# A change to a kernel

A Trainium2 kernel in Tile for eight cores. Each change is traced through the code before it is run; then its result is given, and at the end why.

## The inputs

From the reference program:

~~~python
kernel_name = 'mk_vit_tower_d1_tok_img1024_r4_202159'
~~~

The reference program's inputs, by name, type and shape, before any split over the cores:

~~~text
x: bfloat16 [64, 3, 96, 96]
L0_tok_ln1_g: bfloat16 [768]
L0_tok_ln1_b: bfloat16 [768]
L0_tok_W_proj: bfloat16 [768, 256]
L0_tok_b_proj: bfloat16 [256]
L0_tok_ln2_g: bfloat16 [256]
L0_tok_ln2_b: bfloat16 [256]
L0_tok_cls_token: bfloat16 [1, 1, 256]
L0_tok_pos_emb: bfloat16 [1, 37, 256]
L0_attn_Wq: bfloat16 [256, 256]
L0_attn_bq: bfloat16 [256]
L0_attn_Wk: bfloat16 [256, 256]
L0_attn_bk: bfloat16 [256]
L0_attn_Wv: bfloat16 [256, 256]
L0_attn_bv: bfloat16 [256]
L0_ffn_router_w: bfloat16 [256, 8]
L0_ffn_router_b: bfloat16 [8]
L0_ffn_w1: bfloat16 [8, 256, 1024]
L0_ffn_b1: bfloat16 [8, 1024]
L0_ffn_w2: bfloat16 [8, 1024, 256]
L0_ffn_b2: bfloat16 [8, 256]
L0_ffn_ln_g: bfloat16 [256]
L0_ffn_ln_b: bfloat16 [256]
~~~

## The kernel

This version passes the check below.

~~~python
from concourse import mybir
import concourse.bass as bass
from concourse.libnrt import PhysicalAddress
from concourse.replica_groups import get_dma_mask_from_physical, logical_to_physical_core_id
BF = mybir.dt.bfloat16
F16 = mybir.dt.float16
F32 = mybir.dt.float32
U32 = mybir.dt.uint32
AF = mybir.ActivationFunctionType
ALU = mybir.AluOpType
AX = mybir.AxisListType
ALLC = ("core_a", "core_b", "hbm")
G = [list(range(8))]
NT = 296
TW = [111, 111, 74]
TO = [0, 111, 222]
CAP = 444
EPS = 1e-5
ORDER = (
    "proj.0 ms0.0 ms1.0 csB ln1.0 rs1.0 ccm t1.0 proj.1 cc z.0 bn1.0 ag1.0 ln2.0 rs2.0 u.0 ms0.1 pbm ms1.1 proj.2 pb ln1.1 t1.1 h.0 rs1.1 z.1 bn2.0 bn1.1 "
    "ms0.2 hv.0 ag1.1 Mm ms1.2 ag2.0 t1.2 ln1.2 ln2.1 rs1.2 vm u.1 rs2.1 ln3.0 ha.1 rs3.0 z.2 bn1.2 ag1.2 xn.0 M xp.0 ln2.2 rs2.2 u.2 h.1 um bn2.1 h.2 "
    "ag2.1 xnT.0 ucol bn2.2 tp.0 WvT rwm ln3.1 tT1.0 rs3.1 ag2.2 ln3.2 b1m tT0.0 sc.0 rws rs3.2 xn.1 xp.1 vp.0 b1T xn.2 xp.2 mx.0 rwc xnT.2 xnT.1 p.0 rc.0 "
    "tp.1 v.0 tp.2 tT1.1 pt.0 tT0.1 sc.1 tT0.2 hv.1 tT1.2 sc.2 pT.0 o.0 mx.1 mx.2 p.1 vp.1 vp.2 p.2 h2.0 pt.1 rc.1 v.1 pT.1 v.2 hp.0 bn3.0 pt.2 pT.2 h2T.0 "
    "o.1 o.2 ag3.0 rc.2 lp.0 h2.1 hp.1 hv.2 h2.2 bn3.1 hp.2 ln4.0 bn3.2 rs4.0 h2T.1 ag3.1 h2T.2 ln4.1 lp.1 lg.0 lp.2 ag3.2 nm.0 m8.0 ln4.2 s12.0 rs4.1 mk.0 "
    "rs4.2 lg.1 lg.2 e.0 m8.1 y.0 m8.2 s12.1 e.1 s12.2 mk.1 e.2 mk.2 nm.1 y.1 nm.2 y.2 ge gr gh gl gp XS0 XS1 "
).split()
SPLIT = ('h.1',)
SWAP = ['tT0.0', 'tT0.1', 'tT0.2', 'tT1.0', 'tT1.1', 'tT1.2', 'xnT.2']
def input_shard_spec():
    return {
        "x": (ALLC, None, None, None),
        "L0_ffn_w1": (ALLC, None, None),
        "L0_ffn_b1": (ALLC, None),
        "L0_ffn_w2": (ALLC, None, None),
        "L0_ffn_b2": (ALLC, None),
    }
def kernel(tc, ins, outs):
    nc = tc.nc
    V, S, P, T = nc.vector, nc.scalar, nc.gpsimd, nc.tensor
    out = outs[0]
    ins = {k: v[(slice(None),) * len(v.shape)] for k, v in ins.items()}
    ydr = nc.dram_tensor("ydr", [8 * NT, 256], BF)
    osrc = nc.dram_tensor("osrc", [8 * NT, 256], BF)
    with tc.sbuf_pool(name="cst", bufs=1) as cp, tc.sbuf_pool(name="wk", bufs=1) as wk, \
            tc.sbuf_pool(name="sm", bufs=1) as sm:
        xs = [cp.tile([96, 768], BF, name=f"xs{c}") for c in range(3)]
        W = cp.tile([128, 2, 3, 256], BF, name="W")
        gb = cp.tile([128, 2, 2, 3], BF, name="gb")
        rows = cp.tile([1, 4, 256], BF, name="rows")
        Wq = cp.tile([128, 2, 256], BF, name="Wq")
        Wk = cp.tile([128, 2, 256], BF, name="Wk")
        Wv = cp.tile([128, 2, 256], BF, name="Wv")
        bq = cp.tile([128, 2], BF, name="bq")
        bc = cp.tile([128, 6, 256], BF, name="bc")
        pos = cp.tile([111, 256], BF, name="pos")
        rw = cp.tile([128, 2, 8], BF, name="rw")
        rbb = cp.tile([128, 8], BF, name="rbb")
        w1 = cp.tile([128, 2, 1024], BF, name="w1")
        w2 = cp.tile([128, 8, 256], BF, name="w2")
        b1n = cp.tile([8, 128], BF, name="b1n")
        b2b = cp.tile([128, 256], BF, name="b2b")
        onesb = cp.tile([128, 512], BF, name="onesb")
        idb = cp.tile([128, 128], BF, name="idb")
        idh = cp.tile([128, 128], F16, name="idh")
        idf = cp.tile([128, 128], F32, name="idf")
        zc = cp.tile([128, 1], F32, name="zc")
        osm = cp.tile([128, 111], BF, name="osm")
        PT = wk.tile([128, 6, NT], BF, name="PT")
        SQ = wk.tile([128, 6, NT], BF, name="SQ")
        xw = [wk.tile([96, 6, 128], BF, name=f"xw{c}") for c in range(3)]
        epst = cp.tile([128, 1], F32, name="epst")
        mb = cp.tile([128, 1], F32, name="mb")
        zm = cp.tile([111, 111], BF, name="zm")
        amask = cp.tile([111, 111], BF, name="amask")
        g6 = cp.tile([128, 6], F32, name="g6")
        whi = [wk.tile([128, 257], BF, name=f"whi{c}") for c in range(6)]
        wlo = [wk.tile([128, 256], BF, name=f"wlo{c}") for c in range(6)]
        csB = cp.tile([128, 256], F32, name="csB")
        cc = cp.tile([128, 256], F32, name="cc")
        pb = cp.tile([111, 256], F32, name="pb")
        vals = cp.tile([2, 256], BF, name="vals")
        msk = cp.tile([2, 111], BF, name="msk")
        M = cp.tile([128, 2, 256], F16, name="M")
        ucol = cp.tile([128, 2], F32, name="ucol")
        WvT = cp.tile([128, 2, 256], BF, name="WvT")
        rws = cp.tile([128, 8], F32, name="rws")
        rwc = cp.tile([128, 2, 8], F32, name="rwc")
        b1T = cp.tile([128, 8], F32, name="b1T")
        psA = tc.psum_pool(name="psA", bufs=2)
        pa = psA.__enter__()
        def bank(shape, dt=F32, tag="b"):
            return pa.tile(shape, dt, tag=tag, bufs=1 if tag in ("c0", "wd") else 2, name="bk")
        def warm(pool_tile, n, w=512):
            for _ in range(n):
                T.matmul(pool_tile, onesb[:, 0:128], onesb[:, 0:w], start=True, stop=True)
        xin = ins["x"]
        sy = nc.sync
        KO = (0, 3, 1, 4, 2, 5)
        Wf = W[:].rearrange("p h c e -> p (h c) e")
        gcol = gb[:].rearrange("p a h c -> p a (h c)")
        def xload(eng, c):
            eng.dma_start(out=xs[c][:], in_=xin[:, c, :, :].rearrange("b (q i) w -> b q (i w)", i=8))
        def col(name, j):
            return ins[name].rearrange("(h p c) -> p h c", h=2, c=3)
        ms_ = tc.manual_schedule(engines={mybir.EngineType.PE, mybir.EngineType.Activation, mybir.EngineType.DVE,
                                          mybir.EngineType.Pool, mybir.EngineType.SP})
        ms_.__enter__()
        if True:
            xload(sy, 0)
            S.dma_start(out=W[:], in_=ins["L0_tok_W_proj"].rearrange("(h p c) e -> p h c e", h=2, c=3))
            sy.dma_start(out=gb[:, 0, :, :], in_=col("L0_tok_ln1_g", 0))
            xload(S, 1)
            xload(sy, 2)
            S.preload_act_table_set("natural_log_exp_and_others")
            sy.dma_start(out=gb[:, 1, :, :], in_=col("L0_tok_ln1_b", 1))
            sy.dma_start(out=vals[0:1, :], in_=ins["L0_tok_ln2_b"].unsqueeze(0))
            for b in range(3):
                sy.dma_start(out=pos[b * 37:(b + 1) * 37, :], in_=ins["L0_tok_pos_emb"][0, :, :])
            sy.dma_start(out=bc[:, 0, :], in_=ins["L0_tok_ln2_g"].partition_broadcast(128))
            sy.dma_start(out=Wq[:], in_=ins["L0_attn_Wq"].rearrange("(j p) h -> p j h", j=2))
            sy.dma_start(out=Wk[:], in_=ins["L0_attn_Wk"].rearrange("(j p) h -> p j h", j=2))
            sy.dma_start(out=Wv[:], in_=ins["L0_attn_Wv"].rearrange("(j p) h -> p j h", j=2))
            sy.dma_start(out=w1[:], in_=ins["L0_ffn_w1"][0, :, :].rearrange("(j p) h -> p j h", j=2))
            sy.dma_start(out=w2[:], in_=ins["L0_ffn_w2"][0, :, :].rearrange("(j p) o -> p j o", j=8))
            sy.dma_start(out=b1n[:], in_=ins["L0_ffn_b1"][0, :].rearrange("(j p) -> j p", j=8))
            sy.dma_start(out=bc[:, 2, :], in_=ins["L0_ffn_ln_g"].partition_broadcast(128))
            sy.dma_start(out=bc[:, 3, :], in_=ins["L0_ffn_ln_b"].partition_broadcast(128))
            V.memset(onesb[:], 1.0)
            V.memset(osm[:], 1.0 / 128.0)
            V.memset(zc[:], 0.0)
            V.memset(epst[:], EPS)
            V.memset(PT[:].rearrange("p k (b n) -> p k b n", b=8)[:, :, :, 0:1], 0.0)
            for c in range(6):
                V.memset(whi[c][:, 256:257], 1.0)
            P.affine_select(idb[:], onesb[:, 0:128], [[-1, 128]], ALU.is_equal, 0.0, base=0, channel_multiplier=1)
            P.dma_start(out=rows[:, 0, :], in_=ins["L0_tok_b_proj"].unsqueeze(0))
            P.dma_start(out=vals[1:2, :], in_=ins["L0_tok_cls_token"][0, 0, :].unsqueeze(0))
            P.dma_start(out=bq[:], in_=ins["L0_attn_bq"].rearrange("(j p) -> p j", j=2))
            P.dma_start(out=rw[:], in_=ins["L0_ffn_router_w"].rearrange("(j p) e -> p j e", j=2))
            for b in range(3):
                P.affine_select(mb[:], zc[:] if b == 0 else mb[:], [[0, 1]], ALU.not_equal, -1e4, base=-37 * b, channel_multiplier=1)
            wb = bank([128, 512], tag="wd")
            warm(wb[:], 5)
            pps = []
            def reorder(c):
                V.tensor_copy(xw[c][:].rearrange("p w (i j) -> p w i j", i=8),
                              xs[c][:].rearrange("p (i w j) -> p w i j", i=8, w=6))
            def transp(c):
                pp = bank([128, 6, 96], BF, tag=("c0", "c1", "c1")[c])
                for w in range(6):
                    T.transpose(pp[:, w, :], xw[c][:, w, :], idb[0:96, 0:96])
                pps.append(pp)
            def patch(c, s):
                src = pps[c][:].rearrange("p w (b h s) -> p s b h w", b=8, s=2)[:, s]
                dst = PT[:, s * 3 + c, :].rearrange("p (b n) -> p b n", b=8)[:, :, 1:37].rearrange("p b (h w) -> p b h w", h=6)
                S.copy(dst, src)
            def mkhi(q):
                V.tensor_scalar(whi[q][:, 0:256], Wf[:, q, :], g6[:, q:q + 1], None, ALU.mult)
            def mklo(q):
                V.scalar_tensor_tensor(wlo[q][:], Wf[:, q, :], g6[:, q:q + 1], whi[q][:, 0:256], ALU.mult, ALU.subtract)
            def square(q):
                S.activation(SQ[:, q, :], PT[:, q, :], AF.Square)
            reorder(0)
            V.tensor_copy(idh[:], idb[:])
            V.tensor_copy(idf[:], idb[:])
            transp(0)
            warm(wb[:, 0:256], 5, 256)
            patch(0, 0)
            patch(0, 1)
            V.tensor_copy(g6[:], gb[:, 0, :, :].rearrange("p h c -> p (h c)"))
            mkhi(0)
            mkhi(3)
            reorder(1)
            transp(1)
            warm(wb[:, 0:256], 3, 256)
            square(0)
            patch(1, 0)
            patch(1, 1)
            reorder(2)
            transp(2)
            warm(wb[:, 0:256], 2, 256)
            mkhi(1)
            mkhi(4)
            square(3)
            mkhi(2)
            mkhi(5)
            patch(2, 0)
            patch(2, 1)
            for q in KO:
                mklo(q)
            for q in (1, 4, 2, 5):
                square(q)
            aps = []
            csp = bank([128, 2, 256])
            def proj(t):
                n, o = TW[t], TO[t]
                ap_ = bank([111, 260], tag=f"c{t}")
                for i, q in enumerate(KO):
                    T.matmul(ap_[0:n, 0:257], PT[:, q, o:o + n], whi[q][:], start=(i == 0), stop=False)
                if t == 0:
                    for k in range(6):
                        T.matmul(csp[:, 0, :], gcol[:, 0, k:k + 1].to_broadcast([128, 128]), Wf[:, k, :], start=(k == 0), stop=(k == 5))
                for i, q in enumerate(KO):
                    T.matmul(ap_[0:n, 0:256], PT[:, q, o:o + n], wlo[q][:], start=False, stop=(i == 5))
                for i, q in enumerate(KO):
                    T.matmul(ap_[0:n, 258:259], SQ[:, q, o:o + n], onesb[:, 0:1], start=(i == 0), stop=(i == 5))
                aps.append(ap_)
            proj(0)
            S.mul(csB[:], csp[:, 0, :], -1.0 / 768.0)
            P.dma_start(out=rbb[:], in_=ins["L0_ffn_router_b"].partition_broadcast(128))
            P.dma_start(out=bc[:, 5, :], in_=ins["L0_attn_bv"].partition_broadcast(128))
            P.dma_start(out=b2b[:], in_=ins["L0_ffn_b2"][0, :].partition_broadcast(128))
            V.memset(msk[:], 1.0)
            mk3 = msk[:].rearrange("r (b n) -> r b n", b=3)
            P.affine_select(mk3[:, :, 1:37], mk3[:, :, 1:37], [[0, 3], [0, 36]], ALU.is_equal, 0.0, base=0, channel_multiplier=1)
            P.affine_select(mk3[:, :, 0:1], mk3[:, :, 0:1], [[0, 3], [0, 1]], ALU.is_equal, 0.0, base=-1, channel_multiplier=1)
            P.memset(zm[:], 0.0)
            P.affine_select(amask[:], zm[:], [[-37, 3], [0, 37]], ALU.is_ge, -1e30, base=0, channel_multiplier=1)
            P.affine_select(amask[:], amask[:], [[37, 3], [0, 37]], ALU.is_ge, -1e30, base=36, channel_multiplier=-1)
            P.affine_select(amask[:], amask[:], [[-1, 111]], ALU.not_equal, -1e30, base=0, channel_multiplier=1)
        h2 = [wk.tile([111, 256], F32, name=f"h2{t}") for t in range(3)]
        hb = [wk.tile([111, 256], F32, name=f"hb{t}") for t in range(3)]
        y = [wk.tile([111, 256], BF, name=f"y{t}") for t in range(3)]
        lg = sm.tile([111, 3, 8], F32, name="lg")
        V.memset(lg[:], 0.0)
        m8 = sm.tile([111, 3, 8], F32, name="m8")
        V.memset(m8[:], 0.0)
        xnT = [wk.tile([128, 2, 111], F16, name=f"xnT{t}") for t in range(3)]
        tT = [wk.tile([128, 2, 111], F16, name=f"tT{t}") for t in range(3)]
        def rstd(dst, var, n, mbias=None):
            l = sm.tile([111, 1], F32, tag="lnv", bufs=8, name="lnv")
            S.activation(l[0:n, :], var, AF.Ln, bias=epst[0:n, :])
            S.activation(dst, l[0:n, :], AF.Exp, scale=-0.5, bias=(mbias if mbias is not None else 0.0))
        ops, order = {}, []
        def add(name, eng, dur, deps, fn):
            if name in SWAP:
                eng = "ACT" if eng == "DVE" else "DVE"
            ops[name] = (eng, dur, deps, fn)
            order.append(name)
        def copy(name, out, in_):
            S.copy(out, in_) if ops[name][0] == "ACT" else V.tensor_copy(out, in_)
        def affine(name, out, in_, scale, bias):
            if ops[name][0] == "ACT":
                S.activation(out, in_, AF.Identity, scale=scale, bias=bias)
            else:
                V.tensor_scalar(out, in_, scale, bias, ALU.mult, ALU.add)
        def chain(t):
            n, o = TW[t], TO[t]
            tag = f"c{t}"
            x = {}
            def A(name, eng, dur, deps, fn):
                add(f"{name}.{t}", eng, dur, [q if q in ops else f"{q}.{t}" for q in deps], fn)
            def small(nm, w):
                x[nm] = sm.tile([111, w], F32, name=f"{nm}_{t}")
                return x[nm][0:n, :]
            def big(nm, dt=F32, w=256):
                x[nm] = wk.tile([111, w], dt, name=f"{nm}_{t}")
                return x[nm][0:n, :]
            ms, mv, mv2, mv3 = small("ms", 3), small("mv", 3), small("mv2", 3), small("mv3", 3)
            st, st2, st3, ex = small("st", 6), small("st2", 6), small("st3", 6), small("ex", 3)
            l1, l2, l3, l4, nm = (small(f"l{i}", 1) for i in range(5))
            t1, z, u, h, hv = (big(f"{q}") for q in ("t1", "z", "u", "h", "hv"))
            xn, p, pT, v = big("xn", F16), big("p", F16, 111), big("pT", F16, 111), big("v", F16)
            h2T = wk.tile([128, 2, 111], F32, name=f"h2T_{t}")
            H2, Y = h2[t][0:n, :], y[t][0:n, :]
            ps = {}
            def ln(dst, var):
                return lambda: S.activation(dst, var, AF.Ln, bias=epst[0:n, :])
            def rs(dst, l, mbias=0.0):
                return lambda: S.activation(dst, l, AF.Exp, scale=-0.5, bias=mbias)
            if t:
                A("proj", "PE", 1.95, ["proj." + str(t - 1)], lambda: proj(t))
            A("ms0", "DVE", .13, ["proj"], lambda: V.tensor_scalar(ms[:, 0:1], aps[t][0:n, 256:257], aps[t][0:n, 256:257], 1.0 / 768.0 / 768.0, ALU.mult, ALU.mult))
            A("ms1", "DVE", .07, ["ms0"], lambda: V.scalar_tensor_tensor(ms[:, 1:2], aps[t][0:n, 258:259], 1.0 / 768.0, ms[:, 0:1], ALU.mult, ALU.subtract))
            A("t1", "DVE", .4, ["proj", "csB"], lambda: V.scalar_tensor_tensor(t1, csB[0:n, :], aps[t][0:n, 256:257], aps[t][0:n, 0:256], ALU.mult, ALU.add))
            A("ln1", "ACT", .19, ["ms1"], ln(l1, ms[:, 1:2]))
            A("rs1", "ACT", .1, ["ln1"], rs(ms[:, 2:3], l1))
            if f"z.{t}" in SPLIT:
                A("za", "ACT", .49, ["t1", "rs1"], lambda: S.activation(z, t1, AF.Identity, scale=ms[:, 2:3]))
                A("z", "POOL", .63, ["za", "cc"], lambda: P.tensor_tensor(z, z, cc[0:n, :], ALU.add))
            else:
                A("z", "DVE", .4, ["t1", "rs1", "cc"], lambda: V.scalar_tensor_tensor(z, t1, ms[:, 2:3], cc[0:n, :], ALU.mult, ALU.add))
            A("bn1", "DVE", .335, ["z"], lambda: V.bn_stats(st, z))
            A("ag1", "DVE", .075, ["bn1"], lambda: V.bn_aggr(mv[:, 0:2], st))
            A("ln2", "ACT", .19, ["ag1"], ln(l2, mv[:, 1:2]))
            A("rs2", "ACT", .19, ["ln2"], rs(mv[:, 2:3], l2, mb[0:n, :]))
            A("u", "DVE", .4, ["ag1"], lambda: V.scalar_tensor_tensor(u, z, mv[:, 0:1], bc[0:n, 0, :], ALU.subtract, ALU.mult))
            if f"h.{t}" in SPLIT:
                A("ha", "ACT", .49, ["u", "rs2"], lambda: S.activation(h, u, AF.Identity, scale=mv[:, 2:3]))
                A("h", "POOL", .63, ["ha", "pb"], lambda: P.tensor_tensor(h, h, pb[0:n, :], ALU.add))
            else:
                A("h", "DVE", .4, ["u", "rs2", "pb"], lambda: V.scalar_tensor_tensor(h, u, mv[:, 2:3], pb[0:n, :], ALU.mult, ALU.add))
            A("hv", "POOL", .65, ["h"], lambda: P.tensor_tensor(hv, h, bc[0:n, 5, :], ALU.add))
            A("bn2", "DVE", .335, ["h"], lambda: V.bn_stats(st2, h))
            A("ag2", "DVE", .075, ["bn2"], lambda: V.bn_aggr(mv2[:, 0:2], st2))
            A("ln3", "ACT", .19, ["ag2"], ln(l3, mv2[:, 1:2]))
            A("rs3", "ACT", .1, ["ln3"], rs(mv2[:, 2:3], l3))
            if f"xn.{t}" in SPLIT:
                A("nb", "DVE", .07, ["rs3"], lambda: V.scalar_tensor_tensor(l3, mv2[:, 0:1], -1.0, mv2[:, 2:3], ALU.mult, ALU.mult))
                A("xn", "ACT", .49, ["h", "nb"], lambda: S.activation(xn, h, AF.Identity, scale=mv2[:, 2:3], bias=l3))
            else:
                A("xn", "DVE", .33, ["h", "rs3"], lambda: V.tensor_scalar(xn, h, mv2[:, 0:1], mv2[:, 2:3], ALU.subtract, ALU.mult))
            def f():
                ps["xp"] = bank([128, 2, 112], F16, tag=tag)
                for j in range(2):
                    T.transpose(ps["xp"][:, j, 0:n], xn[:, j * 128:(j + 1) * 128], idh[0:n, 0:n])
            A("xp", "PE", .13, ["xn"], f)
            A("xnT", "ACT", .24, ["xp"], lambda: copy(f"xnT.{t}", xnT[t][:, :, 0:n], ps["xp"][:, :, 0:n]))
            def f():
                ps["tp"] = bank([128, 2, 111], tag=tag)
                for j in range(2):
                    for i in range(2):
                        T.matmul(ps["tp"][:, j, 0:n], M[:, i, j * 128:(j + 1) * 128], xnT[t][:, i, 0:n], start=(i == 0), stop=(i == 1))
            A("tp", "PE", .24, ["xnT", "M"], f)
            A("tT0", "ACT", .24, ["tp", "ucol"], lambda: affine(f"tT0.{t}", tT[t][:, 0, 0:n], ps["tp"][:, 0, 0:n], 1.0 / 256.0, ucol[:, 0:1]))
            A("tT1", "DVE", .25, ["tp", "ucol"], lambda: affine(f"tT1.{t}", tT[t][:, 1, 0:n], ps["tp"][:, 1, 0:n], 1.0 / 256.0, ucol[:, 1:2]))
            def f():
                ps["sc"] = bank([111, 111], tag=tag)
                sc = ps["sc"][0:n, 0:n]
                T.matmul(sc, idb[0:n, 0:n], amask[0:n, 0:n], start=True, stop=False)
                for i in range(2):
                    T.matmul(sc, tT[t][:, i, 0:n], xnT[t][:, i, 0:n], start=False, stop=(i == 1))
            A("sc", "PE", .2, ["tT0", "tT1"], f)
            A("mx", "DVE", .18, ["sc"], lambda: V.tensor_reduce(ex[:, 0:1], ps["sc"][0:n, 0:n], AX.X, ALU.max, negate=True))
            A("p", "ACT", .33, ["mx"], lambda: S.activation(p[:, 0:n], ps["sc"][0:n, 0:n], AF.Exp, bias=ex[:, 0:1], accum_out=ex[:, 1:2]))
            def f():
                ps["v"] = bank([111, 256])
                for i in range(2):
                    T.matmul(ps["v"][0:n, :], xnT[t][:, i, 0:n], WvT[:, i, :], start=(i == 0), stop=(i == 1))
            A("vp", "PE", .28, ["sc", "WvT"], f)
            A("v", "ACT", .264, ["vp"], lambda: copy(f"v.{t}", v, ps["v"][0:n, :]))
            A("rc", "DVE", .075, ["p"], lambda: V.reciprocal(ex[:, 2:3], ex[:, 1:2]))
            def f():
                ps["pt"] = bank([111, 111], F16, tag=tag)
                T.transpose(ps["pt"][0:n, 0:n], p[:, 0:n], idh[0:n, 0:n])
            A("pt", "PE", .08, ["p"], f)
            A("pT", "DVE", .122, ["pt"], lambda: copy(f"pT.{t}", pT[:, 0:n], ps["pt"][0:n, 0:n]))
            def f():
                ps["o"] = bank([111, 256], tag=tag)
                T.matmul(ps["o"][0:n, :], pT[:, 0:n], v, start=True, stop=True)
            A("o", "PE", .15, ["pT", "v"], f)
            A("h2", "DVE", .4, ["o", "rc", "hv"], lambda: V.scalar_tensor_tensor(H2, ps["o"][0:n, :], ex[:, 2:3], hv, ALU.mult, ALU.add))
            def f():
                ps["hp"] = bank([128, 2, 111], tag=tag)
                for j in range(2):
                    T.transpose(ps["hp"][:, j, 0:n], H2[:, j * 128:(j + 1) * 128], idf[0:n, 0:n])
            A("hp", "PE", .22, ["h2"], f)
            A("h2T", "ACT", .24, ["hp"], lambda: copy(f"h2T.{t}", h2T[:, :, 0:n], ps["hp"][:, :, 0:n]))
            A("bn3", "DVE", .335, ["h2"], lambda: V.bn_stats(st3, H2))
            A("ag3", "DVE", .075, ["bn3"], lambda: V.bn_aggr(mv3[:, 0:2], st3))
            A("ln4", "ACT", .19, ["ag3"], ln(l4, mv3[:, 1:2]))
            A("rs4", "ACT", .1, ["ln4"], rs(mv3[:, 2:3], l4))
            def f():
                ps["lp"] = bank([111, 8], tag=tag)
                for j in range(2):
                    T.matmul(ps["lp"][0:n, :], h2T[:, j, 0:n], rwc[:, j, :], start=(j == 0), stop=(j == 1))
            A("lp", "PE", .42, ["h2T", "rwc"], f)
            A("lg", "DVE", .14, ["lp", "rs4"], lambda: V.scalar_tensor_tensor(lg[0:n, t, :], ps["lp"][0:n, :], mv3[:, 2:3], rbb[0:n, :], ALU.mult, ALU.add))
            A("m8", "DVE", .08, ["lg"], lambda: V.max(m8[0:n, t, :], lg[0:n, t, :]))
            A("nm", "DVE", .07, ["rs4"], lambda: V.scalar_tensor_tensor(nm, mv3[:, 0:1], -1.0, mv3[:, 2:3], ALU.mult, ALU.mult))
            A("y", "ACT", .5, ["nm"], lambda: S.activation(Y, H2, AF.Identity, bias=nm, scale=mv3[:, 2:3]))
        add("proj.0", "PE", 0.0, [], lambda: None)
        add("csB", "ACT", 0.0, [], lambda: None)
        pp_ = {}
        def f():
            pp_["cc"] = bank([128, 256])
            for k in range(6):
                T.matmul(pp_["cc"][:], gcol[:, 1, k:k + 1].to_broadcast([128, 128]), Wf[:, k, :], start=(k == 0), stop=False)
            T.matmul(pp_["cc"][:], onesb[0:1, 0:128], rows[:, 0, :], start=False, stop=True)
        add("ccm", "PE", 1.0, [], f)
        add("cc", "ACT", .26, ["ccm"], lambda: S.copy(cc[:], pp_["cc"][:]))
        def f():
            pp_["M"] = bank([128, 2, 256])
            for i in range(2):
                for q in range(2):
                    T.matmul(pp_["M"][:, i, :], Wq[:, q, i * 128:(i + 1) * 128], Wk[:, q, :], start=(q == 0), stop=(q == 1))
        add("Mm", "PE", .5, ["pbm"], f)
        def f():
            pp_["pb"] = bank([111, 256])
            T.matmul(pp_["pb"][:], idb[0:111, 0:111], pos[:], start=True, stop=False)
            T.matmul(pp_["pb"][:], msk[:], vals[:], start=False, stop=True)
        add("pbm", "PE", .4, ["ccm"], f)
        add("pb", "ACT", .26, ["pbm"], lambda: S.copy(pb[:], pp_["pb"][:]))
        add("M", "ACT", .48, ["Mm"], lambda: S.copy(M[:], pp_["M"][:]))
        def f():
            pp_["u"] = bank([128, 2])
            for j in range(2):
                for q in range(2):
                    T.matmul(pp_["u"][:, j:j + 1], Wk[:, q, j * 128:(j + 1) * 128], bq[:, q:q + 1], start=(q == 0), stop=(q == 1))
        add("um", "PE", .15, ["vm"], f)
        add("ucol", "ACT", .06, ["um"], lambda: S.mul(ucol[:], pp_["u"][:], 1.0 / 256.0))
        def f():
            pp_["v"] = bank([128, 2, 256], BF)
            for j in range(2):
                for q in range(2):
                    T.transpose(pp_["v"][:, j, q * 128:(q + 1) * 128], Wv[:, q, j * 128:(j + 1) * 128], idb[:])
        add("vm", "PE", .3, ["Mm"], f)
        add("WvT", "ACT", .48, ["vm"], lambda: S.copy(WvT[:], pp_["v"][:]))
        def f():
            pp_["rw"] = bank([128, 8])
            for j in range(2):
                T.matmul(pp_["rw"][:], onesb[:, 0:128], rw[:, j, :], start=(j == 0), stop=(j == 1))
        add("rwm", "PE", .1, ["um"], f)
        add("rws", "DVE", .07, ["rwm"], lambda: V.tensor_scalar(rws[:], pp_["rw"][:], 1.0 / 256.0, None, ALU.mult))
        def f():
            for j in range(2):
                V.tensor_tensor(rwc[:, j, :], rw[:, j, :], rws[:], ALU.subtract)
        add("rwc", "DVE", .16, ["rws"], f)
        def f():
            pp_["b1"] = bank([128, 8], BF)
            T.transpose(pp_["b1"][:], b1n[:], idb[0:8, 0:8])
        add("b1m", "PE", .1, ["rwm"], f)
        add("b1T", "DVE", .07, ["b1m"], lambda: V.tensor_copy(b1T[:], pp_["b1"][:]))
        for t in range(3):
            chain(t)
        s12 = sm.tile([111, 3], F32, name="s12")
        e1 = sm.tile([111, 3, 8], F32, name="e1")
        mk = sm.tile([111, 3, 8], F32, name="mk")
        gt = sm.tile([111, 3, 8], F32, name="gt")
        GH = sm.tile([111, 3, 8, 2], F16, name="GH")
        XS = sm.tile([16, NT], F16, name="XS")
        P.memset(e1[:], 0.0)
        P.memset(mk[:], 0.0)
        def gate(t):
            n = TW[t]
            add(f"s12.{t}", "DVE", .07, [f"m8.{t}"], lambda: V.tensor_tensor(s12[0:n, t:t + 1], m8[0:n, t, 0:1], m8[0:n, t, 1:2], ALU.add))
            add(f"e.{t}", "ACT", .19, [f"s12.{t}"], lambda: S.activation(e1[0:n, t, :], lg[0:n, t, :], AF.Exp, scale=-2.0, bias=s12[0:n, t:t + 1]))
            add(f"mk.{t}", "DVE", .08, [f"m8.{t}"], lambda: V.tensor_scalar(mk[0:n, t, :], lg[0:n, t, :], m8[0:n, t, 1:2], 1e30, ALU.is_lt, ALU.mult))
        for t in range(3):
            gate(t)
        al = [f"{q}.{t}" for q in ("e", "mk") for t in range(3)]
        add("ge", "DVE", .09, al, lambda: V.scalar_tensor_tensor(gt[:], e1[:], 1.0, mk[:], ALU.add, ALU.add))
        add("gr", "DVE", .22, ["ge"], lambda: V.reciprocal(gt[:], gt[:]))
        add("gh", "DVE", .08, ["gr"], lambda: V.tensor_copy(GH[:, :, :, 0:1], gt[:].unsqueeze(3)))
        add("gl", "DVE", .09, ["gh"], lambda: V.tensor_tensor(GH[:, :, :, 1:2], gt[:].unsqueeze(3), GH[:, :, :, 0:1], ALU.subtract))
        def f():
            pp_["g"] = bank([16, 3, 112], F16)
            for t in range(3):
                T.transpose(pp_["g"][:, t, 0:TW[t]], GH[0:TW[t], t, :, :].rearrange("p e h -> p (e h)"), idh[0:TW[t], 0:TW[t]])
        add("gp", "PE", .25, ["gl"], f)
        add("XS0", "DVE", .18, ["gp"], lambda: V.tensor_copy(XS[:, 0:222].rearrange("p (t n) -> p t n", t=2), pp_["g"][:, 0:2, 0:111]))
        add("XS1", "DVE", .1, ["gp"], lambda: V.tensor_copy(XS[:, 222:296], pp_["g"][:, 2, 0:74]))
        LAT = {"PE": .26, "ACT": .23, "DVE": .2, "POOL": .2}
        began, done, free = {}, {}, dict.fromkeys(LAT, 0.0)
        assert sorted(ORDER) == sorted(order)
        for q in ORDER:
            eng, dur, deps, fn = ops[q]
            ready = max([done[d] + LAT[ops[d][0]] - (.08 if ops[d][0] == eng else 0.0) for d in deps], default=0.0)
            began[q] = max(ready, free[eng])
            done[q] = free[eng] = began[q] + dur
        COLS = 5000
        real = {"proj": 3100, "ccm": 1500, "pbm": 500, "Mm": 1000, "vm": 500, "xp": 200, "tp": 400, "sc": 250, "vp": 500, "pt": 90, "o": 220, "hp": 400}
        hist, last = [(0.0, 3500)], 0.0
        for q in ORDER:
            if ops[q][0] == "PE":
                recent = sum(c for at, c in hist if at > began[q] - 3.4)
                k = min(int((began[q] - last - .12) / .131), -(-(COLS - recent) // 256))
                if q == "xp.0":
                    k = max(k, min(10, int((began[q] - last - .25) / .131)))
                if k > 0:
                    warm(wb[:, 0:256], k, 256)
                    hist.append((began[q], 256 * k))
                hist.append((done[q], real.get(q.split(".")[0], 0)))
                last = done[q]
            ops[q][3]()
        ms_.__exit__(None, None, None)
        X = sm.tile([16, NT], F16, name="X")
        with tc.collective(replica_groups=G, shared_outs=[ydr[:, :], X[:]], sems=4) as cc1:
            yv = ydr[:, :].rearrange("(R n) f -> R n f", R=8)
            ii = []
            i1 = cc1.remote_dma_broadcast_einops(X[:], XS[:], remote_sem=cc1.sems[0], rearrange="R (S a) f -> S (R a) f")
            for t in range(3):
                n, o = TW[t], TO[t]
                ii.append(cc1.remote_dma_broadcast_einops(yv[:, o:o + n, :], y[t][0:n, :], remote_sem=cc1.sems[1 + t], repeat="R p f -> S R p f"))
            cc1.wait_inc(cc1.sems[0], i1, acquire=[X[:]])
            for t in range(3):
                cc1.wait_inc(cc1.sems[1 + t], ii[t], acquire=[ydr[:, :]])
        psA.__exit__(None, None, None)
        on16 = cp.tile([16, 2, 4, 32], F16, name="on16")
        P.memset(on16[:], 1.0)
        sel = cp.tile([16, 2, 128], F16, name="sel")
        for i in range(2):
            P.affine_select(sel[:, i, :], on16[:, i, :, :], [[-4, 4], [0, 32]], ALU.is_ge, 0.0, base=-2 * i, channel_multiplier=1)
            P.affine_select(sel[:, i, :], sel[:, i, :], [[4, 4], [0, 32]], ALU.is_ge, 0.0, base=2 * i + 1, channel_multiplier=-1)
        SS = [2.0 ** -5, 2.0 ** -10, 2.0 ** -15, 2.0 ** -20]
        DL = 2.0 ** -23
        selF = cp.tile([128, 32], F32, name="selF")
        selJ = cp.tile([128, 2, 32], F16, name="selJ")
        V.tensor_reduce(selF[:], idf[:].rearrange("p (q j) -> p j q", q=4), AX.X, ALU.add)
        P.tensor_copy(selJ[:, 0, :], selF[:])
        P.tensor_scalar(selJ[:, 1, :], selF[:], 0.5, None, ALU.mult)
        jrow = cp.tile([128, 32], F32, name="jrow")
        P.iota(jrow[:], [[1, 32]], base=0, channel_multiplier=0, allow_small_or_imprecise_dtypes=True)
        jj = cp.tile([128, 32], F32, name="jj")
        P.tensor_tensor(jj[:], selF[:], jrow[:], ALU.mult)
        pidx = cp.tile([128, 1], F32, name="pidx")
        V.tensor_reduce(pidx[:], jj[:], AX.X, ALU.add)
        IN = [cp.tile([128, 34], F32, name=f"IN{r}") for r in range(5)]
        for r in range(4):
            V.memset(IN[r][:, 0:32], SS[r])
            if r < 3:
                P.tensor_scalar(IN[r][:, 33:34], pidx[:], SS[r + 1] - SS[r], SS[r + 1] - SS[r], ALU.mult, ALU.add)
            else:
                P.tensor_scalar(IN[r][:, 33:34], pidx[:], -SS[r], None, ALU.mult)
        P.tensor_scalar(IN[0][:, 32:33], pidx[:], SS[0], DL, ALU.mult, ALU.add)
        U = cp.tile([111, 111], BF, name="U")
        P.affine_select(U[:], onesb[0:111, 0:111], [[1, 111]], ALU.is_gt, 0.0, base=0, channel_multiplier=-1)
        io = cp.tile([111, 111, 12], F16, name="io")
        P.iota(io[:], [[1, 111], [0, 12]], base=-55, channel_multiplier=0, allow_small_or_imprecise_dtypes=True)
        k4 = cp.tile([111, 4], F32, name="k4")
        P.iota(k4[:], [[1, 4]], base=0, channel_multiplier=0, allow_small_or_imprecise_dtypes=True)
        val = cp.tile([111, 24, 3], F32, name="val")
        P.iota(val[:, :, 0:1].rearrange("p (t r) o -> p t r o", t=3), [[3, 3], [8, 8], [0, 1]], base=0, channel_multiplier=0, allow_small_or_imprecise_dtypes=True)
        P.iota(val[:, :, 1:2], [[0, 24], [0, 1]], base=0, channel_multiplier=1, allow_small_or_imprecise_dtypes=True)
        comb = cp.tile([12, 8], F16, name="comb")
        P.memset(comb[:], 0.0)
        P.affine_select(comb[:, 0:4], comb[:, 0:4], [[-3, 4]], ALU.not_equal, 37.0, base=0, channel_multiplier=1)
        P.affine_select(comb[:, 0:4], comb[:, 0:4], [[-3, 4]], ALU.not_equal, 1.0, base=-1, channel_multiplier=1)
        P.affine_select(comb[:, 4:8], comb[:, 4:8], [[-3, 4]], ALU.not_equal, 1.0, base=-2, channel_multiplier=1)
        zt = cp.tile([128, 592], BF, name="zt")
        P.memset(zt[:], 0.0)
        sy.dma_start(
            out=osrc[:, :].rearrange("n f -> (n f)").rearrange("(r p f) -> p r f", r=8, p=128),
            in_=zt[:].unsqueeze(1).to_broadcast([128, 8, 592]))
        xt = sm.tile([111, 3, 8, 2], F16, name="xt")
        P.memset(xt[:], 0.0)
        V2 = sm.tile([111, 24], F32, name="V2")
        offs = sm.tile([111, 25], F32, name="offs")
        V.memset(offs[:], -55.0)
        z24 = cp.tile([111, 24], F32, name="z24")
        V.memset(z24[:], 0.0)
        for t in range(3):
            n = TW[t]
            P.tensor_tensor(hb[t][0:n, :], h2[t][0:n, :], bc[0:n, 3, :], ALU.add)
        mpe = tc.manual_schedule(engines={mybir.EngineType.PE})
        mpe.__enter__()
        psD = tc.psum_pool(name="psD", bufs=1)
        wd = psD.__enter__().tile([128, 512], F32, name="wd")
        def hot(n, w=256):
            for _ in range(n):
                T.matmul(wd[:, 0:w], onesb[:, 0:128], onesb[:, 0:w], start=True, stop=True)
        with tc.psum_pool(name="psV", bufs=1) as pv, tc.psum_pool(name="psW", bufs=2) as pw:
            VA = pv.tile([128, 512], F32, name="VA")
            VB = pv.tile([128, 512], F32, name="VB")
            cps = pv.tile([128, 34], F32, name="cps")
            V.memset(cps[:], -1.0)
            hot(4)
            for i in range(2):
                T.matmul((VA, VB)[i][:, 0:NT], sel[:, i, :], X[:], start=True, stop=True)
            xtp = pw.tile([111, 3, 16], F16, tag="w", name="xtp")
            for t in range(3):
                n, o = TW[t], TO[t]
                T.transpose(xtp[0:n, t, :], X[:, o:o + n], idh[0:16, 0:16])
            jA = wk.tile([128, NT], BF, name="jA")
            jB = wk.tile([128, NT], BF, name="jB")
            jC = wk.tile([128, 34], BF, name="jC")
            for r in range(4):
                thr = IN[r][:, 32:33]
                cnt = sm.tile([128, 2], F16, tag="cnt", bufs=2, name="cnt")
                V.tensor_scalar(jA[:], VA[:, 0:NT], thr, 0.0, ALU.is_le, ALU.add, accum_out=cnt[:, 0:1])
                with nc.allow_low_precision(reason="counts up to 296 are exact in fp16"):
                    S.activation(jB[:], VB[:, 0:NT], AF.Sign, scale=-1.0, bias=thr, accum_out=cnt[:, 1:2])
                hot(5)
                for i in range(2):
                    T.matmul(cps[:, 0:32], cnt[:, i:i + 1].to_broadcast([128, 128]), selJ[:, i, :], start=(i == 0), stop=(i == 1))
                V.scalar_tensor_tensor(jC[:], cps[:], 8 * NT - 4 * NT / 2 - CAP - 0.6, IN[r][:], ALU.is_lt, ALU.mult, accum_out=IN[r + 1][:, 32:33])
                if r == 0:
                    for t0, t1, n in ((0, 2, 111), (2, 3, 74)):
                        V.tensor_copy(xt[0:n, t0:t1, :, :].rearrange("p t r h -> p t (r h)"), xtp[0:n, t0:t1, :])
                    V.tensor_tensor(V2[:].rearrange("p (t r) -> p t r", t=3), xt[:, :, :, 0:1].squeeze(3), xt[:, :, :, 1:2].squeeze(3), ALU.add)
                    P.tensor_copy(val[:, :, 2:3], V2[:].unsqueeze(2))
            thr = IN[4][:, 32:33]
            hot(4)
            mm = sm.tile([111, 24], BF, name="mm")
            V.tensor_scalar(mm[:], V2[:], thr[0:111, :], None, ALU.is_gt)
            ep = pw.tile([111, 2, 24], F32, tag="w", name="ep")
            T.matmul(ep[:, 0, :], onesb[0:111, 0:111], mm[:], start=True, stop=True)
            T.matmul(ep[:, 1, :], U[:], mm[:], start=True, stop=True)
            vm = sm.tile([111, 24, 3], F32, name="vm")
            P.tensor_tensor(vm[:], val[:], mm[:].unsqueeze(2).to_broadcast([111, 24, 3]), ALU.mult)
            V.tensor_tensor_scan(offs[:, 1:25], ep[:, 0, :], z24[:], -55.0, ALU.add, ALU.add)
            slot = sm.tile([111, 24], F32, name="slot")
            V.tensor_tensor(slot[:], offs[:, 0:24], ep[:, 1, :], ALU.add)
            hi = sm.tile([111, 24], mybir.dt.int32, name="hi")
            V.tensor_scalar(hi[:], slot[:], 1.0 / 111.0, None, ALU.mult)
            lo = sm.tile([111, 24], F16, name="lo")
            V.scalar_tensor_tensor(lo[:], hi[:], -111.0, slot[:], ALU.mult, ALU.add)
            B = sm.tile([111, 24, 4], F32, name="B")
            V.tensor_tensor(B[:], hi[:].unsqueeze(2).to_broadcast([111, 24, 4]), k4[:].unsqueeze(1).to_broadcast([111, 24, 4]), ALU.is_equal)
            D = sm.tile([111, 24, 4, 3], F16, name="D")
            P.tensor_tensor(D[:], B[:].unsqueeze(3).to_broadcast([111, 24, 4, 3]), vm[:].unsqueeze(2).to_broadcast([111, 24, 4, 3]), ALU.mult)
            A = [wk.tile([111, 111, 12], F16, name=f"A{i}") for i in range(2)]
            for i in range(2):
                V.tensor_tensor(A[i][:], io[:], lo[:, i * 12:(i + 1) * 12].unsqueeze(1).to_broadcast([111, 111, 12]), ALU.is_equal)
            rp = pw.tile([12, 111], F32, tag="w", name="rp")
            for c in range(24):
                T.matmul(rp[:], D[:, c, :, :].rearrange("p k v -> p (k v)"), A[c // 12][:, :, c % 12], start=(c == 0), stop=(c == 23))
            Rt = sm.tile([12, 111], F16, name="Rt")
            V.tensor_copy(Rt[:], rp[:])
            rq = pw.tile([111, 2, 4], F32, tag="w", name="rq")
            T.matmul(rq[:].rearrange("p a k -> p (a k)"), Rt[:], comb[:], start=True, stop=True)
            gidx = sm.tile([111, 4], U32, name="gidx")
            V.tensor_copy(gidx[:], rq[:, 0, :])
            R = sm.tile([111, 4], F32, name="R")
            V.tensor_copy(R[:], rq[:, 1, :])
            emp = sm.tile([111, 4], F32, name="emp")
            V.tensor_scalar(emp[:], R[:], 0.0, 100000.0, ALU.is_le, ALU.mult)
            sidx = sm.tile([111, 4], U32, name="sidx")
            V.tensor_tensor(sidx[:], gidx[:], emp[:], ALU.add)
        recv = [wk.tile([111, 8, 256], BF, name=f"recv{t}") for t in range(3)]
        with tc.psum_pool(name="psE", bufs=2) as pe, tc.psum_pool(name="psH", bufs=3) as ph:
            xg = []
            for k in range(4):
                g = wk.tile([111, 256], BF, name=f"xg{k}")
                P.indirect_dma_start(out=g[:], out_offset=None, in_=ydr[:, :],
                                     in_offset=bass.IndirectOffsetOnAxis(ap=gidx[:, k:k + 1], axis=0))
                xg.append(g)
            scat, xinTs, hTs, oos = [], [], [], []
            def xpose(k):
                xinT = wk.tile([128, 2, 111], BF, name=f"xinT{k}")
                tp = pe.tile([128, 2, 112], BF, tag="tp", bufs=2, name="tp")
                for j in range(2):
                    T.transpose(tp[:, j, 0:111], xg[k][:, j * 128:(j + 1) * 128], idb[0:111, 0:111])
                V.tensor_copy(xinT[:], tp[:, :, 0:111])
                xinTs.append(xinT)
                hTs.append(wk.tile([128, 8, 111], BF, name=f"hT{k}"))
            def ffn2(g):
                k, jh = g // 8, g % 8
                if jh == 0:
                    oo = pe.tile([111, 256], F32, tag="oo", bufs=2, name="oo")
                    oos.append(oo)
                    T.matmul(oo[:], osm[:], b2b[:], start=True, stop=False)
                T.matmul(oos[k][:], hTs[k][:, jh, :], w2[:, jh, :], start=False, stop=(jh == 7))
                if jh == 7:
                    oe = wk.tile([111, 256], BF, name=f"oe{k}")
                    V.tensor_scalar(oe[:], oos[k][:], R[:, k:k + 1], None, ALU.mult)
                    si = P.indirect_dma_start(out=osrc[:, :], out_offset=bass.IndirectOffsetOnAxis(ap=sidx[:, k:k + 1], axis=0),
                                              in_=oe[:], in_offset=None, bounds_check=8 * NT - 1, oob_is_err=False)
                    for q in scat:
                        tc.declare_no_dep(si.ins, q.ins, reason="disjoint token rows")
                    scat.append(si)
            hot(16)
            xpose(0)
            hot(5)
            for g in range(32):
                k, jh = g // 8, g % 8
                if jh == 5 and k < 3:
                    xpose(k + 1)
                hps = ph.tile([128, 512], F32, tag="h", name="hps")
                for j in range(2):
                    T.matmul(hps[:, 0:111], w1[:, j, jh * 128:(jh + 1) * 128], xinTs[k][:, j, :], start=(j == 0), stop=(j == 1))
                gelu = S.activation(hTs[k][:, jh, :], hps[:, 0:111], AF.Gelu, bias=b1T[:, jh:jh + 1])
                if g >= 3:
                    ffn2(g - 3)
            for g in range(29, 32):
                ffn2(g)
            hot(36)
            mpe.__exit__(None, None, None)
        psD.__exit__(None, None, None)
        with tc.collective(replica_groups=G, shared_outs=[r[:] for r in recv], sems=3) as cc2:
            ov = osrc[:, :].rearrange("(S n) f -> S n f", S=8)
            ii = []
            for t in range(3):
                n, o = TW[t], TO[t]
                ii.append(cc2.remote_dma_broadcast_einops(recv[t][0:n, :, :], ov[:, o:o + n, :], remote_sem=cc2.sems[t], rearrange="R S p f -> S p R f"))
            for t in range(3):
                cc2.wait_inc(cc2.sems[t], ii[t], acquire=[recv[t][:]])
        pre = S.preload_act_table_set("natural_log_exp_and_others")
        tc.add_manual_dep(pre.ins, gelu.ins.name, mybir.DependencyInfo(mybir.DependencyClass.NoSync, mybir.DependencyReason.DATA), reason="table after the last gelu")
        res = [wk.tile([111, 256], BF, name=f"res{t}") for t in range(3)]
        fin = [wk.tile([111, 8, 256], BF, name=f"fin{t}") for t in range(3)]
        with tc.psum_pool(name="psF", bufs=1) as pf:
            fps = []
            for t in range(3):
                n = TW[t]
                fp = pf.tile([111, 256], F32, name=f"fp{t}")
                for r in range(8):
                    T.matmul(fp[0:n, :], idb[0:n, 0:n], recv[t][0:n, r, :], start=(r == 0), stop=(r == 7))
                fps.append(fp)
            st4 = [sm.tile([111, 6], F32, name=f"st4_{t}") for t in range(3)]
            mv4 = [sm.tile([111, 3], F32, name=f"mv4_{t}") for t in range(3)]
            u4 = [wk.tile([111, 256], F32, name=f"u4_{t}") for t in range(3)]
            def stats(t):
                V.bn_stats(st4[t][0:TW[t], :], fps[t][0:TW[t], :])
            def aggr(t):
                n = TW[t]
                V.bn_aggr(mv4[t][0:n, 0:2], st4[t][0:n, :])
                rstd(mv4[t][0:n, 2:3], mv4[t][0:n, 1:2], n)
            def center(t):
                n = TW[t]
                V.scalar_tensor_tensor(u4[t][0:n, :], fps[t][0:n, :], mv4[t][0:n, 0:1], bc[0:n, 2, :], ALU.subtract, ALU.mult)
            def norm(t):
                n = TW[t]
                V.scalar_tensor_tensor(res[t][0:n, :], u4[t][0:n, :], mv4[t][0:n, 2:3], hb[t][0:n, :], ALU.mult, ALU.add)
            with tc.manual_schedule(engines={mybir.EngineType.DVE}):
                for f, t in ((stats, 0), (aggr, 0), (center, 0), (stats, 1), (norm, 0), (aggr, 1), (center, 1), (stats, 2), (norm, 1),
                             (aggr, 2), (center, 2), (norm, 2)):
                    f(t)
        outv = out[:, :, :].rearrange("(R b) n f -> R (b n) f", R=8)
        with tc.collective(replica_groups=G, shared_outs=[f[:] for f in fin], sems=3, stream="fin") as cc3:
            for arm in tc.SwitchCoreId([mybir.EngineType.Pool, mybir.EngineType.SP, mybir.EngineType.Activation]):
                r = arm.logical % 8
                def phys(k):
                    return logical_to_physical_core_id(arm.logical - r + k, arm.node_id_4)
                root = PhysicalAddress.from_phys(phys(0), node_id=arm.node_id_4)
                for t in range(3 if r else 0):
                    n = TW[t]
                    cc3.remote_dma(fin[t][0:n, r, :], res[t][0:n, :], remote_sem=cc3.sems[t], pid=root.pnc, routing_id=root.rid,
                                   dma_engine_mask=get_dma_mask_from_physical(arm.pa.phys, phys(0)))
                if r == 0:
                    total = sum(get_dma_mask_from_physical(phys(k), phys(0)).bit_count() for k in range(1, 8))
                    cc3.wait_entry_barrier(synchronizes=[f[:] for f in fin])
                    for t in range(3):
                        n, o = TW[t], TO[t]
                        P.dma_start(out=outv[0, o:o + n, :], in_=res[t][0:n, :])
                    for t in range(3):
                        n, o = TW[t], TO[t]
                        cc3.wait_inc(cc3.sems[t], total, acquire=[fin[t][:]])
                        (sy, S, sy)[t].dma_start(out=outv[1:8, o:o + n, :].rearrange("R p f -> p R f"), in_=fin[t][0:n, 1:8, :])
~~~

## The check

Each version is built for the chip and then run in the instruction-level simulator with its race detector on. The run must end, and the outputs must be finite and agree with the reference within bounds. A version can fail by a data race, a semaphore race, a deadlock, NaN or inf, wrong values, a read of memory that it has not written, or a refusal by the build. The simulator fills memory that was never written with NaN and refuses most reads of bytes that still belong to an earlier tile. Tile gives a tile its slot at its first write; tiles of one tag take their slots in the order in which the code first writes them, while other ready work may be reordered; a deadlock over slots is found when the kernel is built.

## Change 1, to the kernel above

~~~diff
--- before.py
+++ after.py
@@ -505,8 +505,8 @@
         P.tensor_scalar(IN[0][:, 32:33], pidx[:], SS[0], DL, ALU.mult, ALU.add)
         U = cp.tile([111, 111], BF, name="U")
         P.affine_select(U[:], onesb[0:111, 0:111], [[1, 111]], ALU.is_gt, 0.0, base=0, channel_multiplier=-1)
-        io = cp.tile([111, 111, 12], F16, name="io")
-        P.iota(io[:], [[1, 111], [0, 12]], base=-55, channel_multiplier=0, allow_small_or_imprecise_dtypes=True)
+        io = cp.tile([111, 111, 8], F16, name="io")
+        P.iota(io[:], [[1, 111], [0, 8]], base=-55, channel_multiplier=0, allow_small_or_imprecise_dtypes=True)
         k4 = cp.tile([111, 4], F32, name="k4")
         P.iota(k4[:], [[1, 4]], base=0, channel_multiplier=0, allow_small_or_imprecise_dtypes=True)
         val = cp.tile([111, 24, 3], F32, name="val")
@@ -572,29 +572,32 @@
             thr = IN[4][:, 32:33]
             hot(4)
             mm = sm.tile([111, 24], BF, name="mm")
-            V.tensor_scalar(mm[:], V2[:], thr[0:111, :], None, ALU.is_gt)
-            ep = pw.tile([111, 2, 24], F32, tag="w", name="ep")
-            T.matmul(ep[:, 0, :], onesb[0:111, 0:111], mm[:], start=True, stop=True)
-            T.matmul(ep[:, 1, :], U[:], mm[:], start=True, stop=True)
+            rsum = sm.tile([111, 1], BF, name="rsum")
+            with nc.allow_low_precision(reason="counts up to 24 are exact in bf16"):
+                V.tensor_scalar(mm[:], V2[:], thr[0:111, :], 0.0, ALU.is_gt, ALU.add, accum_out=rsum[:])
+            ep = pw.tile([111, 1], F32, tag="w", name="ep")
+            T.matmul(ep[:], U[:], rsum[:], start=True, stop=True)
             vm = sm.tile([111, 24, 3], F32, name="vm")
             P.tensor_tensor(vm[:], val[:], mm[:].unsqueeze(2).to_broadcast([111, 24, 3]), ALU.mult)
-            V.tensor_tensor_scan(offs[:, 1:25], ep[:, 0, :], z24[:], -55.0, ALU.add, ALU.add)
+            V.tensor_tensor_scan(offs[:, 1:25], mm[:], z24[:], -55.0, ALU.add, ALU.add)
+            hi = sm.tile([111, 24], mybir.dt.int32, name="hi")
+            V.tensor_scalar(hi[:], offs[:, 0:24], ep[:], 1.0 / 111.0, ALU.add, ALU.mult)
             slot = sm.tile([111, 24], F32, name="slot")
-            V.tensor_tensor(slot[:], offs[:, 0:24], ep[:, 1, :], ALU.add)
-            hi = sm.tile([111, 24], mybir.dt.int32, name="hi")
-            V.tensor_scalar(hi[:], slot[:], 1.0 / 111.0, None, ALU.mult)
+            V.tensor_scalar(slot[:], offs[:, 0:24], ep[:], None, ALU.add)
             lo = sm.tile([111, 24], F16, name="lo")
             V.scalar_tensor_tensor(lo[:], hi[:], -111.0, slot[:], ALU.mult, ALU.add)
             B = sm.tile([111, 24, 4], F32, name="B")
-            V.tensor_tensor(B[:], hi[:].unsqueeze(2).to_broadcast([111, 24, 4]), k4[:].unsqueeze(1).to_broadcast([111, 24, 4]), ALU.is_equal)
-            D = sm.tile([111, 24, 4, 3], F16, name="D")
-            P.tensor_tensor(D[:], B[:].unsqueeze(3).to_broadcast([111, 24, 4, 3]), vm[:].unsqueeze(2).to_broadcast([111, 24, 4, 3]), ALU.mult)
-            A = [wk.tile([111, 111, 12], F16, name=f"A{i}") for i in range(2)]
-            for i in range(2):
-                V.tensor_tensor(A[i][:], io[:], lo[:, i * 12:(i + 1) * 12].unsqueeze(1).to_broadcast([111, 111, 12]), ALU.is_equal)
+            P.tensor_tensor(B[:], hi[:].unsqueeze(2).to_broadcast([111, 24, 4]), k4[:].unsqueeze(1).to_broadcast([111, 24, 4]), ALU.is_equal)
+            A, D = [], []
+            for i in range(3):
+                c = slice(i * 8, i * 8 + 8)
+                A.append(wk.tile([111, 111, 8], F16, name=f"A{i}"))
+                V.tensor_tensor(A[i][:], io[:], lo[:, c].unsqueeze(1).to_broadcast([111, 111, 8]), ALU.is_equal)
+                D.append(sm.tile([111, 8, 4, 3], F16, name=f"D{i}"))
+                P.tensor_tensor(D[i][:], B[:, c, :].unsqueeze(3).to_broadcast([111, 8, 4, 3]), vm[:, c, :].unsqueeze(2).to_broadcast([111, 8, 4, 3]), ALU.mult)
             rp = pw.tile([12, 111], F32, tag="w", name="rp")
             for c in range(24):
-                T.matmul(rp[:], D[:, c, :, :].rearrange("p k v -> p (k v)"), A[c // 12][:, :, c % 12], start=(c == 0), stop=(c == 23))
+                T.matmul(rp[:], D[c // 8][:, c % 8, :, :].rearrange("p k v -> p (k v)"), A[c // 8][:, :, c % 8], start=(c == 0), stop=(c == 23))
             Rt = sm.tile([12, 111], F16, name="Rt")
             V.tensor_copy(Rt[:], rp[:])
             rq = pw.tile([111, 2, 4], F32, tag="w", name="rq")
@@ -626,20 +629,20 @@
                 hTs.append(wk.tile([128, 8, 111], BF, name=f"hT{k}"))
             def ffn2(g):
                 k, jh = g // 8, g % 8
-                if jh == 0:
-                    oo = pe.tile([111, 256], F32, tag="oo", bufs=2, name="oo")
-                    oos.append(oo)
-                    T.matmul(oo[:], osm[:], b2b[:], start=True, stop=False)
-                T.matmul(oos[k][:], hTs[k][:, jh, :], w2[:, jh, :], start=False, stop=(jh == 7))
+                T.matmul(oos[k], hTs[k][:, jh, :], w2[:, jh, :], start=False, stop=(jh == 7))
                 if jh == 7:
                     oe = wk.tile([111, 256], BF, name=f"oe{k}")
-                    V.tensor_scalar(oe[:], oos[k][:], R[:, k:k + 1], None, ALU.mult)
+                    V.tensor_scalar(oe[:], oos[k], R[:, k:k + 1], None, ALU.mult)
                     si = P.indirect_dma_start(out=osrc[:, :], out_offset=bass.IndirectOffsetOnAxis(ap=sidx[:, k:k + 1], axis=0),
                                               in_=oe[:], in_offset=None, bounds_check=8 * NT - 1, oob_is_err=False)
                     for q in scat:
                         tc.declare_no_dep(si.ins, q.ins, reason="disjoint token rows")
                     scat.append(si)
-            hot(16)
+            for k in range(2):
+                oo = pe.tile([111, 2, 256], F32, tag="oo", bufs=2, name="oo")
+                T.matmul(oo[:], osm[:], b2b[:].unsqueeze(1).to_broadcast([128, 2, 256]), start=True, stop=False)
+                oos += [oo[:, 0, :], oo[:, 1, :]]
+            hot(12)
             xpose(0)
             hot(5)
             for g in range(32):
~~~

### Trace

1. The diff, hunk by hunk.
- `io` shrinks from `[111, 111, 12]` to `[111, 111, 8]` F16, and its iota pattern becomes `[0, 8]`.
- `mm` is now produced with a row accumulator `rsum` (BF, `[111, 1]`). `ep` shrinks to `[111, 1]` in tag "w", with one matmul against `U` in place of two.
- The scan reads `mm` instead of `ep[:, 0, :]`. `hi` and `slot` take `ep[:]` as a PSUM pointer scalar.
- `B` moves from Vector to GpSimd. `A` and `D` become three pieces of 8 columns each, and the `rp` loop indexes by `c // 8`, `c % 8`.
- `oo` becomes two `[111, 2, 256]` F32 tiles written before the loop. `oos` holds four views, `ffn2` loses its bias matmul, and `hot(16)` becomes `hot(12)`.

2. The accumulator. `V.tensor_scalar(mm[:], V2[:], thr[0:111, :], 0.0, ALU.is_gt, ALU.add, accum_out=rsum[:])` has the form of the `jA` line: compare, reduce by add. `mm` keeps its 0/1 values. Does a bf16 sum lose anything or trip a precision check? A row holds at most 24, bf16 holds integers to 256 exactly, and the line sits inside `nc.allow_low_precision`. Closed.

3. Slot numbering. `U` keeps 1 where i - p > 0, so `ep[i]` is the sum of `rsum[p]` for p < i: all selected entries on earlier partitions. The scan starts at -55 and adds `mm` along the row, so `offs[:, 0:24]` is -55 plus the selected entries before column c in that row; `V.memset(offs[:], -55.0)` supplies column 0.
- Row 0: `ep` = 0, so its first selected entry gets -55 and its second -54.
- A middle row with 200 selected entries before it and a third selected entry at column 9: -55 + 2 + 200 = 147.
- The last of 444 gets 388.
The numbering is now row by row instead of column by column, but each selected entry still has a unique number.

4. Does the new order change a result? Slot s decides only which column k and partition carries a token. `gidx`, `R` and `sidx` are all built from that same slot through `rp` and `comb`, and the scatter goes back to `sidx`. Empty slots give R = 0 and an index past the bound, as before. Rows remain disjoint, so `declare_no_dep` still describes the scatters. A permutation of slots leaves each token's output in its own row.

5. `hi` is (offs + ep) / 111 converted to int32. At -55 the quotient is -0.495, giving 0; at 55 it is 0.495, giving 0; at 56 it is 0.5045, giving 1; at 388 it is 3.4955, giving 3. `lo` stays within -55..55, the range of `io`. For 147, `hi` = 1 and `lo` = 36. An unselected trailing entry may reach 389, giving 4, which matches no `k4`; its `vm` is 0 in any case. Unselected entries elsewhere share a slot number but carry `vm` = 0.

6. Operand legality on Vector. `ep[:]` is PSUM F32 used as a pointer scalar, with the tensor input `offs` in SBUF. The Trainium skill's page "PSUM — Partial Sum Buffer" limits Vector to one PSUM tensor input and does not count pointer scalars; here there is no PSUM tensor input at all. The scan has two SBUF tensor inputs, `mm` and `z24`. Could that hit the quadrant rule? Both start at partition 0, so they share a quadrant. The mixed dtypes bf16 and fp32 are converted on load. Legal.

7. `B` on GpSimd reads `hi` (int32, SBUF) and `k4` (F32, SBUF) and writes SBUF F32. No PSUM operand is involved. Is int32 against fp32 compared correctly? The skill's GPSIMD page says the ordinary elementwise path computes in fp32, and values 0..4 are exact there. It does not list compare operations for that engine, so a small doubt about `is_equal` remains. `D[i]` then reads `B` on GpSimd: each partition is read where it was written, so the warning about cores reading each other's partitions does not apply, and Tile orders the pair.

8. Pieces of `A` and `D`. For i = 0, 1, 2 the slice `c` is 0:8, 8:16, 16:24. In the `rp` loop: c = 0 takes piece 0 column 0; c = 7 takes piece 0 column 7; c = 8 takes piece 1 column 0; c = 23 takes piece 2 column 7. Rebinding `c` from slice to integer happens before the loop uses it. Each piece is fully written. `io` and the `A` tiles together were 3 × 2664 = 7992 bytes and are now 4 × 1776 = 7104, so SBUF does not grow there. `D` totals 576 bytes both ways.

9. Tag "w", two slots: first writes in the order `xtp`, `ep`, `rp`, `rq`. `xtp` is read at r = 0, before `rp` needs its slot. `ep` is read by `hi` and `slot`, both of which precede what `rp` depends on; `rq` takes that slot after `rp`. No cycle.

10. PSUM space in the FFN. `[111, 2, 256]` F32 is 2 × 256 × 4 = 2048 bytes, exactly one bank. The total is `tp` 2, `oo` 2, `h` 3, `wd` 1 = 8 banks, the limit and no more. One bias matmul has 512 output columns in one bank, which is allowed. Its moving operand is `b2b` with a zero-step middle dim, partition dim intact, and the same free shape as the output.

11. Written-bits. The bias matmul with `start=True` sets bits on all 512 columns. `ffn2` uses `start=False` everywhere, and no later `start=True` goes to an `oo` bank. So by the written bits alone k = 0 and k = 1 both accumulate onto the bias: `osm` is 1/128 over 128 equal rows, giving b2 once. Does `stop=True` at g = 7 on half 0 spoil half 1? The PSUM page measured that `last_mm` has no effect on hardware, so on the chip half 1's bits remain set for g = 8..15.

12. Bank conflict. After g = 7, Vector reads `oos[0]`, and g = 8 writes `oos[1]` in the same bank. Without ordering this would collide, since disjoint columns still do. Both are views of the same tile, and Tile serializes same-bank accesses of two engines within a tensor. Could that serialization deadlock? The Vector read waits only on matmul g = 7, and matmul g = 8 waits on the Vector read; the chain is acyclic and costs only a stall. The same holds at g = 23/24 for the second tile.

13. Early placement. The bias matmuls come first on the tensor queue after `rq`; they may wait for `psV`/`psW` tiles to be released, whose last readers (`gidx`, `R`) depend only on earlier tensor work. Two `oo` tiles fit two slots, so no third first write waits. `oos` is filled before `ffn2(0)` at g = 3, with four entries for k = 0..3. `b2b` and `osm` were written in the first part. `hot(12)` only warms `wd`.

14. Forecast. No fault was found. The riskiest new access is the pair of halves sharing one bank: the matmul into `oo[:, 1, :]` beside Vector's read of `oo[:, 0, :]`. It closes because `oos += [oo[:, 0, :], oo[:, 1, :]]` keeps both views in one tracked tile. The residual doubts are the GpSimd comparison and the 3-D matmul operands at build time. The version should pass.

Verdict before the run: it passes the check (chance of passing: 84 in 100).

### Result

The version was refused by the build.

~~~text
AssertionError: tensor_tensor on nc.gpsimd: is_equal with in0 dt.int32, in1 dt.float32 and out dt.float32 has no Pool-engine datapath: with a floating-point out the Pool engine runs only pow, or add, subtract and mult on floating-point inputs (neuron-cc: NCC_IBIR766 "the Pool engine only supports pow/add/subtract/mult for float TensorTensor", or NCC_IXCG966 / NCC_IXCG083 when in0 is a 32- or 64-bit integer); use nc.vector.tensor_tensor
~~~

## Why change 1 failed

Another version passed the same check. Against the failing version (the hunks that bear on the fault; one other is left out):

~~~diff
--- before.py
+++ after.py
@@ -584,10 +584,10 @@
             V.tensor_scalar(hi[:], offs[:, 0:24], ep[:], 1.0 / 111.0, ALU.add, ALU.mult)
             slot = sm.tile([111, 24], F32, name="slot")
             V.tensor_scalar(slot[:], offs[:, 0:24], ep[:], None, ALU.add)
+            B = sm.tile([111, 24, 4], F32, name="B")
+            V.tensor_tensor(B[:], hi[:].unsqueeze(2).to_broadcast([111, 24, 4]), k4[:].unsqueeze(1).to_broadcast([111, 24, 4]), ALU.is_equal)
             lo = sm.tile([111, 24], F16, name="lo")
             V.scalar_tensor_tensor(lo[:], hi[:], -111.0, slot[:], ALU.mult, ALU.add)
-            B = sm.tile([111, 24, 4], F32, name="B")
-            P.tensor_tensor(B[:], hi[:].unsqueeze(2).to_broadcast([111, 24, 4]), k4[:].unsqueeze(1).to_broadcast([111, 24, 4]), ALU.is_equal)
             A, D = [], []
             for i in range(3):
                 c = slice(i * 8, i * 8 + 8)
~~~

The message names a `tensor_tensor` on `nc.gpsimd` with `is_equal`, in0 int32, in1 float32 and out float32. The changed block has one such instruction: `P.tensor_tensor(B[:], hi[:]..., k4[:]..., ALU.is_equal)`. There `hi` is declared `mybir.dt.int32`, `k4` is F32 and `B` is F32. The change moved this line from `V` to `P` and left its operation and dtypes alone.

The rule comes from the message: with a floating-point output the Pool engine runs only pow, or add, subtract and mult on floating-point inputs. `is_equal` is none of these, and `hi` is not floating-point either. The assertion stops the build at this instruction. The other GpSimd `tensor_tensor` calls of the block, for `vm` and `D[i]`, use `ALU.mult` on floating-point operands and fall within the rule.

In the passing kernel the same comparison stood on `V`, which protected it. The printed hunk of the repair puts it back as `V.tensor_tensor(B[:], ..., ALU.is_equal)`, ahead of `lo`. That cures the fault, since the comparison now runs on an engine the message itself recommends.

On a chip. The build refuses this version, so no program exists and nothing reaches a chip.

The trace in hindsight. Step 7 went wrong. It asked whether int32 against fp32 compares correctly on GpSimd and answered from value range: "values 0..4 are exact there". That settles precision, not whether the engine has the operation at all. It noted that the page "does not list compare operations for that engine", then left this as "a small doubt", and step 14 carried it into the pass forecast.

The printed code gave a hint: every `P.tensor_tensor` in the passing kernel is `ALU.add` or `ALU.mult` on floating-point operands, while each `is_equal` through `tensor_tensor` is on `V`, and `B` had been there too. That is suggestive only; the rule itself is in the message.

Step 4 says "Empty slots give R = 0 and an index past the bound, as before", which the `emp` line supports. Step 10's count of 8 banks adds up. Step 12's shared-bank halves were not run, because the build stopped.

To carry over. When a change moves a `tensor_tensor` from Vector to GpSimd, check the operation together with the input and output dtypes against what the Pool engine accepts; exact values do not make a comparison legal there.
